# A change to a kernel

A Trainium2 kernel in Tile for eight cores. Each change is traced through the code before it is run; then its result is given, and at the end why.

## The inputs

From the reference program:

~~~python
kernel_name = 'mk_adj_resnorm_d4_adj_256_89f9fb'
~~~

The reference program's inputs, by name, type and shape, before any split over the cores:

~~~text
x: bfloat16 [16, 1024, 256]
adj: bfloat16 [16, 1024, 1024]
L0_gnn_W_q: bfloat16 [256, 256]
L0_gnn_W_k: bfloat16 [256, 256]
L0_gnn_W_v: bfloat16 [256, 256]
L0_gnn_W_e: bfloat16 [8, 1]
L0_gnn_W_o: bfloat16 [256, 256]
L1_gnn_gamma: bfloat16 [256]
L1_gnn_beta: bfloat16 [256]
L1_gnn_W_self: bfloat16 [256, 256]
L1_gnn_W_neigh: bfloat16 [256, 256]
L2_gnn_W_rel: bfloat16 [256, 256]
L2_gnn_b_rel: bfloat16 [256]
L2_gnn_W_root: bfloat16 [256, 256]
L2_gnn_ln_gamma: bfloat16 [256]
L2_gnn_ln_beta: bfloat16 [256]
L3_gnn_eps: bfloat16 [1]
L3_gnn_W1: bfloat16 [256, 512]
L3_gnn_b1: bfloat16 [512]
L3_gnn_W2: bfloat16 [512, 256]
L3_gnn_b2: bfloat16 [256]
~~~

## The kernel

This version passes the check below. Lines that stand in the diff are not repeated here, as marked.

~~~python
from collections import deque
from contextlib import ExitStack
import concourse.bass as bass
from concourse import mybir
from concourse.masks import make_identity
BF = mybir.dt.bfloat16
F32 = mybir.dt.float32
I32 = mybir.dt.int32
ACT = mybir.ActivationFunctionType
ALU = mybir.AluOpType
PSUM = bass.MemoryType.PSUM
BIG = 1e30
# ... lines 13 to 19 stand in the diff
def kernel(tc, ins, outs):
    with ExitStack() as es:
        _body(tc, tc.nc, ins, outs, es)
def _body(tc, nc, ins, outs, es):
    nc.scalar.preload_act_table_set("natural_log_exp_and_others")
    const = es.enter_context(tc.tile_pool(name="const", bufs=1))
    sb = es.enter_context(tc.tile_pool(name="sb", bufs=2))
    small = es.enter_context(tc.tile_pool(name="small", bufs=4))
    ps_ = es.enter_context(tc.tile_pool(name="ps", bufs=1, space=PSUM))
    def bank(shape, dt, tag="mm"):
        return ps_.tile(shape, dt, name=tag, tag=tag, bufs={"sc": 5, "mm": 2, "acc": 1}[tag])
    xnat = [const.tile([128, T, D], BF, name=f"x0_{b}") for b in range(NB)]
    nat = {}
    def load_x(b):
        nc.sync.dma_start(out=xnat[b][:], in_=ins["x"][b].rearrange("(p t) f -> p t f", t=T))
    def load_adj(b, c):
        nat[b, c] = sb.tile([128, 2, 1024], BF, name="nat", tag="nat", bufs=3)
        nc.sync.dma_start(out=nat[b, c][:], in_=ins["adj"][b].rearrange("(p t) j -> p t j", t=T)[:, 2 * c : 2 * c + 2, :])
    def load_w(name, kt, cols, eng, temp=False):
        w = sb.tile([128, kt, cols], BF, name="P", tag="P", bufs=8) if temp else const.tile([128, kt, cols], BF, name="w_" + name)
        eng.dma_start(out=w[:], in_=ins[name].rearrange("(k p) o -> p k o", p=128))
        return w
    load_x(0)
    we_b = const.tile([128, H], BF, name="we_b")
    nc.scalar.dma_start(out=we_b[:], in_=ins["L0_gnn_W_e"].rearrange("h o -> (o h)").partition_broadcast(128))
    wk, wq = (load_w("L0_gnn_W_" + c, 2, D, nc.scalar, True) for c in "kq")
    load_adj(0, 0)
    wv = load_w("L0_gnn_W_v", 2, D, nc.scalar, True)
    load_adj(0, 1)
    wo = load_w("L0_gnn_W_o", 2, D, nc.sync, True)
    load_adj(0, 2)
    warm = sb.tile([128, 512], BF, name="P", tag="P", bufs=8)
    nc.gpsimd.memset(warm[:], 0.0)
    ident = const.tile([128, 128], BF, name="ident")
    make_identity(nc, ident[:])
    pow2 = const.tile([128, H], F32, name="pow2")
    for h in range(H):
        nc.gpsimd.memset(pow2[:, h : h + 1], float(1 << h))
    eps_t = const.tile([128, 1], F32, name="eps_t")
    nc.gpsimd.memset(eps_t[:], EPS)
    vx = [const.tile([128, T, H, HD + 1], BF, name=f"vx{b}") for b in range(NB)]
    for b in range(NB):
        nc.gpsimd.memset(vx[b][:, :, :, HD : HD + 1], 1.0)
    wef = const.tile([128, H], F32, name="wef")
    neg = const.tile([128, H], F32, name="neg")
    sgn = const.tile([128, H], F32, name="sgn")
    mask = const.tile([128, 1], F32, name="mask")
    maski = const.tile([128, 1], I32, name="maski")
    diag = const.tile([128, H, 128], BF, name="diag")
    def edge_weights():
        nc.vector.tensor_copy(out=wef[:], in_=we_b[:])
        nc.vector.tensor_scalar(out=neg[:], in0=wef[:], scalar1=0.0, scalar2=None, op0=ALU.is_lt)
        nc.vector.tensor_scalar(out=sgn[:], in0=neg[:], scalar1=-2.0, scalar2=1.0, op0=ALU.mult, op1=ALU.add)
        nc.vector.tensor_tensor(out=neg[:], in0=neg[:], in1=pow2[:], op=ALU.mult)
        nc.vector.reduce_sum(out=mask[:], in_=neg[:], axis=mybir.AxisListType.X)
        nc.vector.tensor_copy(out=maski[:], in_=mask[:])
        nc.vector.tensor_tensor(out=wef[:], in0=wef[:], in1=sgn[:], op=ALU.mult)
        nc.vector.tensor_scalar(out=wef[:], in0=wef[:], scalar1=1e-20, scalar2=None, op0=ALU.max)
        nc.vector.tensor_tensor(out=wef[:], in0=wef[:], in1=sgn[:], op=ALU.mult)
        for h in range(H):
            nc.vector.tensor_scalar(out=diag[:, h, :], in0=ident[:], scalar1=wef[:, h : h + 1], scalar2=None, op0=ALU.mult)
    def signs(eng, heads):
        v = eng.value_load(maski[0:1, 0:1], min_val=0, max_val=255)
        return {h: eng.snap((v >> h) & 1, min_val=0, max_val=1) for h in heads}
    wT = {}
    def w_transpose(nm, w, eng, tag="sc"):
        ps = bank([128, 2, D], BF, tag)
        for kt in range(2):
            for ot in range(2):
                nc.tensor.transpose(ps[:, kt, ot * 128 : (ot + 1) * 128], w[:, ot, kt * 128 : (kt + 1) * 128], ident[:])
        wT[nm] = const.tile([128, 2, D], BF, name=f"wT{nm}")
        eng(out=wT[nm][:], in_=ps[:])
    adjT = [const.tile([128, T, 1024], BF, name=f"adjT{b}") for b in range(NB)]
    qT = [const.tile([128, 2, 1024], BF, name=f"qT{b}") for b in range(NB)]
    kT = [const.tile([128, 2, 1024], BF, name=f"kT{b}") for b in range(NB)]
    s_in = [const.tile([128, T], F32, name=f"s_in{b}") for b in range(NB)]
    s_out = [const.tile([128, T], F32, name=f"s_out{b}") for b in range(NB)]
    apn = {}
    for b in range(NB):
        nc.gpsimd.memset(s_out[b][:], 0.0)
    xT = [None] * NB
    def cp(e, out, in_):
        (nc.scalar.copy if e == "A" else nc.vector.tensor_copy)(out=out, in_=in_)
    def x_transpose(b, tag, e):
        xT[b] = sb.tile([128, 2, 1024], BF, name="xT", tag="xT", bufs=1)
        for f in range(2):
            ps = bank([128, 1024], BF, tag)
            for t in range(T):
                nc.tensor.transpose(ps[:, t * 128 : (t + 1) * 128], xnat[b][:, t, f * 128 : (f + 1) * 128], ident[:])
            cp(e[f], xT[b][:, f, :], ps[:])
    def proj(b, nm, hg, ih, tag, e):
        dst = (qT if nm == "q" else kT)[b]
        ps = bank([128, 512], F32, tag)
        sl = slice(ih * 512, (ih + 1) * 512)
        for k in range(2):
            nc.tensor.matmul(ps[:], wT[nm][:, k, hg * 128 : (hg + 1) * 128], xT[b][:, k, sl], start=(k == 0), stop=(k == 1))
        if nm == "k":
            cp(e, dst[:, hg, sl], ps[:])
        elif e == "A":
            nc.scalar.mul(out=dst[:, hg, sl], in_=ps[:], mul=HD**-0.5)
        else:
            nc.vector.tensor_scalar(out=dst[:, hg, sl], in0=ps[:], scalar1=HD**-0.5, scalar2=None, op0=ALU.mult)
    def vproj(b, j2, tag, e):
        ps = bank([128, 2, D], F32, tag)
        for u in range(2):
            for k in range(2):
                jt = j2 * 2 + u
                nc.tensor.matmul(ps[:, u, :], xT[b][:, k, jt * 128 : (jt + 1) * 128], wT["v"][:, k, :], start=(k == 0), stop=(k == 1))
        cp(e, vx[b][:, j2 * 2 : j2 * 2 + 2, :, 0:HD], ps[:].rearrange("p u (h d) -> p u h d", d=HD))
    def adj_T(b, c, u, tag, e):
        ps = bank([128, T, 128], BF, tag)
        for tj in range(T):
            nc.tensor.transpose(ps[:, tj, :], nat[b, c][:, u, bass.DynSlice(tj, 128, T)], ident[:])
        t = 2 * c + u
        cp(e, adjT[b][:, :, t * 128 : (t + 1) * 128], ps[:])
    def adj_mask(b, c, u, pool_an):
        if u == 0:
            apn[b, c] = sb.tile([128, 2, T, IB], BF, name="apn", tag="apn", bufs=2)
        src = adjT[b][:, :, (2 * c + u) * 128 : (2 * c + u + 1) * 128]
        us = slice(u * 128, (u + 1) * 128)
        m = sb.tile([128, T, 128], BF, name="msk", tag="msk", bufs=2)
        nc.vector.tensor_scalar(out=m[:], in0=src, scalar1=0.0, scalar2=-BIG, op0=ALU.is_equal, op1=ALU.mult)
        nc.vector.tensor_tensor(out=apn[b, c][:, 0, :, us], in0=src, in1=m[:], op=ALU.add)
        (nc.gpsimd if pool_an else nc.vector).tensor_tensor(out=apn[b, c][:, 1, :, us], in0=src, in1=m[:], op=ALU.subtract)
    def pool_sum(dst, src, n, length):
        t = sb.tile([128, 1024], F32, name="tree", tag="tree", bufs=1)
        v = t[:, 0 : n * length // 2].rearrange("p (n l) -> p n l", n=n)
        half = length // 2
        nc.gpsimd.tensor_tensor(out=v, in0=src[:, :, 0:half], in1=src[:, :, half:length], op=ALU.add)
        while half > 2:
            half //= 2
# ... lines 151 to 169 stand in the diff
    def attention(b):
        pend = deque()
        def av(n):
            while len(pend) > n:
                ib, hg, jp, r, p, acc = pend.popleft()
                for u in range(2):
                    for it in range(2):
                        first = jp == 0 and u == 0 and r == 0 and it == 0
                        last = jp == 3 and u == 1 and r == 3 and it == 1
                        if first:
                            acc.append(bank([128, 2, 4, HD + 1], F32, "acc"))
                        nc.tensor.matmul(acc[0][:, it, r, :], p[:, u, it * 128 : (it + 1) * 128], vx[b][:, jp * 2 + u, hg * 4 + r, :],
                                         start=first, stop=last, skip_group_check=True)
                if jp == 3 and r == 3:
                    w = rs[b][:, ib, hg, :, :]
                    nc.vector.reciprocal(out=w, in_=acc[0][:, :, :, HD])
                    nc.vector.tensor_tensor(out=att[b, ib][:, :, hg * 128 : (hg + 1) * 128].rearrange("p t (h d) -> p t h d", d=HD),
                                            in0=acc[0][:, :, :, 0:HD], in1=w.unsqueeze(3).to_broadcast([128, 2, 4, HD]), op=ALU.mult)
        for ib in range(4):
            isl = slice(ib * IB, (ib + 1) * IB)
            att[b, ib] = sb.tile([128, 2, D], BF, name="att", tag="att", bufs=3)
            for hg in range(2):
                acc = []
                for jp in range(4):
                    j0 = jp * 2
                    lag = len(pend)
                    sc = [None] * 4
                    def bias(r, sel):
                        return apn[b, ib][:, bass.ds(sel[hg * 4 + r], 1), j0 : j0 + 2, :].rearrange("p o j i -> p (o j) i")
                    for r in range(4):
                        sc[r] = bank([128, 2, IB], F32, "sc")
                        if r not in DVE_HEADS[b]:
                            nc.tensor.matmul(sc[r][:], diag[:, hg * 4 + r, :], bias(r, sel_pe), start=True, stop=False, skip_group_check=True)
                        if r < 3:
                            lag -= 1
                            av(max(lag, 2))
                    for u in range(2):
                        for r in range(4):
                            nc.tensor.matmul(sc[r][:, u, :], kT[b][32 * r : 32 * r + 32, hg, (j0 + u) * 128 : (j0 + u + 1) * 128],
                                             qT[b][32 * r : 32 * r + 32, hg, isl], start=(u == 0 and r in DVE_HEADS[b]), stop=(u == 1),
                                             tile_position=(32 * r, 0), skip_group_check=True)
                    av(2)
                    for r in range(4):
                        h = hg * 4 + r
                        if r in DVE_HEADS[b]:
                            nc.vector.scalar_tensor_tensor(out=sc[r][:], in0=bias(r, sel_dve), scalar=wef[:, h : h + 1], in1=sc[r][:], op0=ALU.mult, op1=ALU.add)
                    for r in range(4):
                        p = sb.tile([128, 2, IB], BF, name="P", tag="P", bufs=8)
                        nc.scalar.activation(out=p[:], in_=sc[r][:], func=ACT.Exp)
                        pend.append((ib, hg, jp, r, p, acc))
# ... lines 220 to 268 stand in the diff
            for u in range(2):
# ... lines 270 to 362 stand in the diff
            isl = slice(ih * 512, (ih + 1) * 512)
            ps = bank([128, 512], F32)
            for k in range(2):
                nc.tensor.matmul(ps[:], W["w1"][:, k, m * 128 : (m + 1) * 128], h3[:, k, isl], start=(k == 0), stop=(k == 1))
            if m % 2 == 0:
                nc.scalar.activation(out=hid[ih][:, m, :], in_=ps[:], func=ACT.Relu, bias=W["b1"][:, m : m + 1])
# ... lines 369 to 443 stand in the diff
        W["wn"], W["ws"] = load_w("L1_gnn_W_neigh", 2, D, nc.gpsimd), load_w("L1_gnn_W_self", 2, D, nc.gpsimd)
        def load_vec(name, kt):
            v = const.tile([128, kt], BF, name="v_" + name)
            nc.gpsimd.dma_start(out=v[:], in_=ins[name].rearrange("(k p) -> p k", p=128))
            vf = const.tile([128, kt], F32, name="vf_" + name)
            nc.gpsimd.tensor_copy(out=vf[:], in_=v[:])
            return vf
        W["g1"], W["be1"] = load_vec("L1_gnn_gamma", 2), load_vec("L1_gnn_beta", 2)
        W["wsum"] = const.tile([128, 2, D], BF, name="wsum")
        nc.gpsimd.tensor_tensor(out=W["wsum"][:], in0=W["ws"][:], in1=W["wn"][:], op=ALU.add)
        W["wrel"], W["wroot"] = load_w("L2_gnn_W_rel", 2, D, nc.gpsimd), load_w("L2_gnn_W_root", 2, D, nc.gpsimd)
# ... lines 455 to 465 stand in the diff
        nc.gpsimd.dma_start(out=epsb[:], in_=ins["L3_gnn_eps"][:].partition_broadcast(128))
        eps1 = const.tile([128, 1], F32, name="eps1")
# ... lines 468 to 539 stand in the diff
~~~

## The check

Each version is built for the chip and then run in the instruction-level simulator with its race detector on. The run must end, and the outputs must be finite and agree with the reference within bounds. A version can fail by a data race, a semaphore race, a deadlock, NaN or inf, wrong values, a read of memory that it has not written, or a refusal by the build. The simulator fills memory that was never written with NaN and refuses most reads of bytes that still belong to an earlier tile. Tile gives a tile its slot at its first write; tiles of one tag take their slots in the order in which the code first writes them, while other ready work may be reordered; a deadlock over slots is found when the kernel is built.

## Change 1, to the kernel above

~~~diff
--- before.py
+++ after.py
@@ -13,7 +13,7 @@
 EPS = 1e-5
 NB, T, D, H, HD = 2, 8, 256, 8, 32
 IB = 256
-DVE_HEADS = ((), (3,))
+DVE_HEADS = ((3,), (2, 3))
 def input_shard_spec():
     ax = ("core_a", "core_b", "hbm")
     return {"x": (ax, None, None), "adj": (ax, None, None)}
@@ -151,19 +151,18 @@
             nc.gpsimd.tensor_tensor(out=v[:, :, 0:half], in0=v[:, :, 0:half], in1=v[:, :, half : 2 * half], op=ALU.add)
         nc.gpsimd.tensor_tensor(out=dst, in0=v[:, :, 0], in1=v[:, :, 1], op=ALU.add)
     def degrees(b, c):
-        z2 = small.tile([128, 2], F32, name="dg2", tag="dg2")
-        pool_sum(z2[:], nat[b, c][:], 2, 1024)
-        inv_sqrt(s_in[b][:, 2 * c : 2 * c + 2], z2[:], 1.0, 2)
+        pool_sum(s_in[b][:, 2 * c : 2 * c + 2], nat[b, c][:], 2, 1024)
         z = small.tile([128, T], F32, name="dg", tag="dg")
         pool_sum(z[:], adjT[b][:, :, c * 256 : (c + 1) * 256], T, 256)
         nc.gpsimd.tensor_tensor(out=s_out[b][:], in0=z[:], in1=s_out[b][:], op=ALU.add)
-    def inv_sqrt(dst, src, sg, n):
+    def inv_sqrt(dst, sg, n):
         z = small.tile([128, n], F32, name="z", tag=f"z{n}")
-        nc.vector.tensor_scalar(out=z[:], in0=src, scalar1=0.0, scalar2=None, op0=ALU.is_equal)
-        nc.vector.tensor_tensor(out=dst, in0=src, in1=z[:], op=ALU.add)
+        nc.vector.tensor_scalar(out=z[:], in0=dst, scalar1=0.0, scalar2=None, op0=ALU.is_equal)
+        nc.vector.tensor_tensor(out=dst, in0=dst, in1=z[:], op=ALU.add)
+        nc.vector.tensor_scalar(out=z[:], in0=z[:], scalar1=-sg, scalar2=sg, op0=ALU.mult, op1=ALU.add)
         nc.scalar.activation(out=dst, in_=dst, func=ACT.Ln)
         nc.scalar.activation(out=dst, in_=dst, func=ACT.Exp, scale=-0.5)
-        nc.vector.tensor_scalar(out=z[:], in0=z[:], scalar1=-sg, scalar2=sg, op0=ALU.mult, op1=ALU.add)
+        yield
         nc.vector.tensor_tensor(out=dst, in0=dst, in1=z[:], op=ALU.mult)
     att = {}
     rs = [const.tile([128, 4, 2, 2, 4], F32, name=f"rs{b}") for b in range(NB)]
@@ -220,49 +219,61 @@
                     yield
         av(0)
         yield
-    def ln(y, xo, xh=None, act=False):
+    def ln(y, xo, xh=None):
+        n = 2 if xh is None else 4
         st = small.tile([128, 2, 6], F32, name="st", tag="st")
         mv = small.tile([128, 2, 2], F32, name="mv", tag="mv")
-        rstd = small.tile([128, 2], F32, name="rstd", tag="rstd")
+        ve = small.tile([128, 4], F32, name="ve", tag="ve")
         nmr = small.tile([128, 2], F32, name="nmr", tag="nmr")
         for u in range(2):
             nc.vector.bn_stats(out=st[:, u, :], in_=y[:, u, :])
             nc.vector.bn_aggr(out=mv[:, u, :], in_=st[:, u, :])
-        nc.scalar.activation(out=rstd[:], in_=mv[:, :, 1], func=ACT.Ln, bias=eps_t[:])
-        nc.scalar.activation(out=rstd[:], in_=rstd[:], func=ACT.Exp, scale=-0.5)
-        nc.vector.scalar_tensor_tensor(out=nmr[:], in0=mv[:, :, 0], scalar=-1.0, in1=rstd[:], op0=ALU.mult, op1=ALU.mult)
-        for u in range(2):
-            if act:
-                nc.scalar.activation(out=xo[:, u, :], in_=y[:, u, :], func=ACT.Identity, scale=rstd[:, u : u + 1], bias=nmr[:, u : u + 1])
-            else:
-                nc.vector.tensor_scalar(out=xo[:, u, :], in0=y[:, u, :], scalar1=rstd[:, u : u + 1], scalar2=nmr[:, u : u + 1], op0=ALU.mult, op1=ALU.add)
+        nc.vector.tensor_scalar(out=ve[:, 0:2], in0=mv[:, :, 1], scalar1=EPS, scalar2=None, op0=ALU.add)
         if xh is not None:
-            r2 = small.tile([128, 2], F32, name="r2", tag="r2")
-            nc.vector.tensor_tensor(out=r2[:], in0=rstd[:], in1=rstd[:], op=ALU.mult)
-            nc.vector.tensor_tensor(out=r2[:], in0=r2[:], in1=mv[:, :, 1], op=ALU.mult)
-            nc.scalar.activation(out=r2[:], in_=r2[:], func=ACT.Ln, bias=eps_t[:])
-            nc.scalar.activation(out=r2[:], in_=r2[:], func=ACT.Exp, scale=-0.5)
+            nc.vector.reciprocal(out=ve[:, 2:4], in_=ve[:, 0:2])
+            nc.vector.tensor_tensor(out=ve[:, 2:4], in0=ve[:, 2:4], in1=mv[:, :, 1], op=ALU.mult)
+            nc.vector.tensor_scalar(out=ve[:, 2:4], in0=ve[:, 2:4], scalar1=EPS, scalar2=None, op0=ALU.add)
+        nc.scalar.activation(out=ve[:, 0:n], in_=ve[:, 0:n], func=ACT.Ln)
+        nc.scalar.activation(out=ve[:, 0:n], in_=ve[:, 0:n], func=ACT.Exp, scale=-0.5)
+        yield
+        nc.vector.scalar_tensor_tensor(out=nmr[:], in0=mv[:, :, 0], scalar=-1.0, in1=ve[:, 0:2], op0=ALU.mult, op1=ALU.mult)
+        for u in range(2):
+            nc.vector.tensor_scalar(out=xo[:, u, :], in0=y[:, u, :], scalar1=ve[:, u : u + 1], scalar2=nmr[:, u : u + 1], op0=ALU.mult, op1=ALU.add)
+        if xh is not None:
             for u in range(2):
-                nc.vector.tensor_scalar(out=xh[:, u, :], in0=xo[:, u, :], scalar1=r2[:, u : u + 1], scalar2=None, op0=ALU.mult)
+                nc.vector.tensor_scalar(out=xh[:, u, :], in0=xo[:, u, :], scalar1=ve[:, 2 + u : 3 + u], scalar2=None, op0=ALU.mult)
     class Lazy(dict):
         def __init__(self, tag, shape, bufs):
             self.tag, self.shape, self.bufs = tag, shape, bufs
         def __missing__(self, b):
             self[b] = sb.tile(self.shape, BF, name=self.tag, tag=self.tag, bufs=self.bufs)
             return self[b]
-    x1 = x2 = x3 = xo4 = Lazy("xs", [128, T, D], 2)
-    hT = [Lazy("hT", [128, 2, 1024], 2)] * 2
+    xs = Lazy("xs", [128, T, D], 2)
+    hT = Lazy("hT", [128, 2, 1024], 2)
     us = [Lazy("us", [128, T, D], 3) for _ in range(2)]
     W = {}
+    done = set()
+    chains = []
     def tsl(c):
         return slice(2 * c, 2 * c + 2)
-    def to_T(b, l, c, src, g, be):
+    def new(tag, dt, bufs):
+        return sb.tile([128, 2, D], dt, name=tag, tag=tag, bufs=bufs)
+    def to_T(b, c, src, g, be, e):
         ps = bank([128, 2, 256], BF)
         for f in range(2):
             for u in range(2):
                 nc.tensor.transpose(ps[:, f, u * 128 : (u + 1) * 128], src[:, u, f * 128 : (f + 1) * 128], ident[:])
         for f in range(2):
-            nc.vector.tensor_scalar(out=hT[l][b][:, f, c * 256 : (c + 1) * 256], in0=ps[:, f, :], scalar1=g[:, f : f + 1], scalar2=be[:, f : f + 1], op0=ALU.mult, op1=ALU.add)
+            dst = hT[b][:, f, c * 256 : (c + 1) * 256]
+            if e == "A":
+                nc.scalar.activation(out=dst, in_=ps[:, f, :], func=ACT.Identity, scale=g[:, f : f + 1], bias=be[:, f : f + 1])
+            else:
+                nc.vector.tensor_scalar(out=dst, in0=ps[:, f, :], scalar1=g[:, f : f + 1], scalar2=be[:, f : f + 1], op0=ALU.mult, op1=ALU.add)
+    def weight_mm(ps, b, c, w, start=True, stop=True):
+        for u in range(2):
+            t = 2 * c + u
+            for k in range(2):
+                nc.tensor.matmul(ps[:, u, :], hT[b][:, k, t * 128 : (t + 1) * 128], w[:, k, :], start=start and k == 0, stop=stop and k == 1)
     def post(b, c):
         ps = bank([128, 2, 256], BF)
         for f in range(2):
@@ -270,93 +281,125 @@
                 nc.tensor.transpose(ps[:, f, u * 128 : (u + 1) * 128], att[b, c][:, u, f * 128 : (f + 1) * 128], ident[:])
         aT = sb.tile([128, 2, 256], BF, name="aT", tag="aT")
         nc.vector.tensor_copy(out=aT[:], in_=ps[:])
-        yield
+        isq = inv_sqrt(s_in[b][:, 2 * c : 2 * c + 2], 1.0, 2)
+        next(isq)
+        yield 0.3
         ps = bank([128, 2, D], F32)
         for u in range(2):
             for k in range(2):
                 nc.tensor.matmul(ps[:, u, :], aT[:, k, u * 128 : (u + 1) * 128], wT["o"][:, k, :], start=(k == 0), stop=(k == 1))
-        y = sb.tile([128, 2, D], F32, name="y", tag="y", bufs=2)
+        y, xh = new("y", F32, 2), new("xh", BF, 3)
+        next(isq, None)
         nc.vector.tensor_tensor(out=y[:], in0=ps[:], in1=xnat[b][:, tsl(c), :], op=ALU.add)
-        xh = sb.tile([128, 2, D], BF, name="xh", tag="xh", bufs=3)
-        ln(y, x1[b][:, tsl(c), :], xh)
-        yield
-        to_T(b, 0, c, xh, W["g1"], W["be1"])
-        yield
+        l = ln(y, xs[b][:, tsl(c), :], xh)
+        next(l)
+        yield 0.55
+        next(l, None)
+        yield 0.05
+        to_T(b, c, xh, W["g1"], W["be1"], "D")
+        yield 0.3
         ps = bank([128, 2, D], F32)
-        for u in range(2):
-            for k in range(2):
-                t = 2 * c + u
-                nc.tensor.matmul(ps[:, u, :], hT[0][b][:, k, t * 128 : (t + 1) * 128], W["wn"][:, k, :], start=(k == 0), stop=(k == 1))
+        weight_mm(ps, b, c, W["wn"])
         for u in range(2):
             t = 2 * c + u
             nc.vector.tensor_scalar(out=us[0][b][:, t, :], in0=ps[:, u, :], scalar1=s_in[b][:, t : t + 1], scalar2=None, op0=ALU.mult)
-        yield
-    def layer1(b):
-        inv_sqrt(s_out[b][:], s_out[b][:], -1.0, T)
+        done.add(("post", b, c))
+        yield 0.55
+    def chain1(b, c, ps, w):
+        for u in range(2):
+            t = 2 * c + u
+            nc.vector.scalar_tensor_tensor(out=w[:, u, :], in0=ps[:, u, :], scalar=s_out[b][:, t : t + 1], in1=w[:, u, :], op0=ALU.mult, op1=ALU.add)
+        yield
+        a = new("a", F32, 2)
+        nc.scalar.activation(out=a[:], in_=w[:], func=ACT.Abs)
+        nc.scalar.activation(out=a[:], in_=a[:], func=ACT.Exp, scale=-1.0)
+        nc.scalar.activation(out=a[:], in_=a[:], func=ACT.Ln, bias=1.0)
+        nc.vector.scalar_tensor_tensor(out=w[:], in0=w[:], scalar=0.0, in1=xs[b][:, tsl(c), :], op0=ALU.max, op1=ALU.add)
+        yield
+        y, xh = new("y", F32, 2), new("xh", BF, 3)
+        nc.vector.tensor_tensor(out=y[:], in0=w[:], in1=a[:], op=ALU.add)
+        l = ln(y, xs[b][:, tsl(c), :], xh)
+        next(l)
+        yield
+        next(l, None)
+        yield
+        to_T(b, c, xh, W["g2"], W["be2"], "A")
+        yield
+        ps = bank([128, 2, D], F32)
+        weight_mm(ps, b, c, W["wrel"])
+        nc.scalar.copy(out=us[1][b][:, tsl(c), :], in_=ps[:])
+        done.add(("l1", b, c))
+    def chain2(b, c, ps):
+        y, xx = new("y", F32, 2), new("xx", BF, 2)
+        nc.vector.tensor_scalar(out=xx[:], in0=xs[b][:, tsl(c), :], scalar1=2.0, scalar2=None, op0=ALU.mult)
+        nc.vector.scalar_tensor_tensor(out=y[:], in0=ps[:], scalar=0.0, in1=xx[:], op0=ALU.max, op1=ALU.add)
+        l = ln(y, xs[b][:, tsl(c), :])
+        next(l)
+        yield
+        next(l, None)
+        done.add(("l2", b, c))
+    def chain3(b, c, ps):
+        y = new("y", F32, 2)
+        nc.vector.tensor_tensor(out=y[:], in0=ps[:], in1=xs[b][:, tsl(c), :], op=ALU.add)
+        l = ln(y, xs[b][:, tsl(c), :])
+        next(l)
+        yield
+        next(l, None)
+        done.add(("l3", b, c))
+        if c % 2 == 1:
+            gather(b, c // 2)
+    def all_done(*key):
+        return all(key + (c,) in done for c in range(4))
+    def layers(b):
+        while not all_done("post", b):
+            yield 0
+        isq = inv_sqrt(s_out[b][:], -1.0, T)
+        next(isq)
+        yield 0.05
+        next(isq, None)
         for c in range(4):
-            w = sb.tile([128, 2, D], F32, name="w", tag="w", bufs=2)
+            w = new("w", F32, 3)
             ps = bank([128, 2, D], F32)
-            for u in range(2):
-                t = 2 * c + u
-                for k in range(2):
-                    nc.tensor.matmul(ps[:, u, :], hT[0][b][:, k, t * 128 : (t + 1) * 128], W["wsum"][:, k, :], start=(k == 0), stop=(k == 1))
+            weight_mm(ps, b, c, W["wsum"])
             nc.scalar.copy(out=w[:], in_=ps[:])
-            yield
+            yield 0.55
             ps = bank([128, 2, D], F32)
             for u in range(2):
                 t = 2 * c + u
                 for jt in range(T):
                     nc.tensor.matmul(ps[:, u, :], adjT[b][:, jt, t * 128 : (t + 1) * 128], us[0][b][:, jt, :], start=(jt == 0), stop=(jt == T - 1))
-                yield
-            for u in range(2):
-                t = 2 * c + u
-                nc.vector.scalar_tensor_tensor(out=w[:, u, :], in0=ps[:, u, :], scalar=s_out[b][:, t : t + 1], in1=w[:, u, :], op0=ALU.mult, op1=ALU.add)
-            a = sb.tile([128, 2, D], F32, name="a", tag="a", bufs=2)
-            nc.scalar.activation(out=a[:], in_=w[:], func=ACT.Abs)
-            nc.scalar.activation(out=a[:], in_=a[:], func=ACT.Exp, scale=-1.0)
-            nc.scalar.activation(out=a[:], in_=a[:], func=ACT.Ln, bias=1.0)
-            nc.vector.scalar_tensor_tensor(out=w[:], in0=w[:], scalar=0.0, in1=x1[b][:, tsl(c), :], op0=ALU.max, op1=ALU.add)
-            y = sb.tile([128, 2, D], F32, name="y", tag="y", bufs=2)
-            nc.vector.tensor_tensor(out=y[:], in0=w[:], in1=a[:], op=ALU.add)
-            xh = sb.tile([128, 2, D], BF, name="xh", tag="xh", bufs=3)
-            ln(y, x2[b][:, tsl(c), :], xh)
-            yield
-            to_T(b, 1, c, xh, W["g2"], W["be2"])
-            yield
-            ps = bank([128, 2, D], F32)
-            for u in range(2):
-                t = 2 * c + u
-                for k in range(2):
-                    nc.tensor.matmul(ps[:, u, :], hT[1][b][:, k, t * 128 : (t + 1) * 128], W["wrel"][:, k, :], start=(k == 0), stop=(k == 1))
-            nc.scalar.copy(out=us[1][b][:, tsl(c), :], in_=ps[:])
-            yield
-    def layer2(b):
+                if u == 1:
+                    chains.append(chain1(b, c, ps, w))
+                yield 1.05
+        while not all_done("l1", b):
+            yield 0
         for c in range(4):
-            xx = sb.tile([128, 2, D], BF, name="xx", tag="xx", bufs=2)
-            nc.gpsimd.tensor_tensor(out=xx[:], in0=x2[b][:, tsl(c), :], in1=x2[b][:, tsl(c), :], op=ALU.add)
             ps = bank([128, 2, D], F32)
             for u in range(2):
                 t = 2 * c + u
                 nc.tensor.matmul(ps[:, u, :], one_row[:], W["brel"][:], start=True, stop=False)
                 for k in range(2):
-                    nc.tensor.matmul(ps[:, u, :], hT[1][b][:, k, t * 128 : (t + 1) * 128], W["wroot"][:, k, :], start=False, stop=False)
+                    nc.tensor.matmul(ps[:, u, :], hT[b][:, k, t * 128 : (t + 1) * 128], W["wroot"][:, k, :], start=False, stop=False)
                 for jt in range(T):
                     nc.tensor.matmul(ps[:, u, :], adjT[b][:, jt, t * 128 : (t + 1) * 128], us[1][b][:, jt, :], start=False, stop=(jt == T - 1))
-                yield
-            y = sb.tile([128, 2, D], F32, name="y", tag="y", bufs=2)
-            nc.vector.scalar_tensor_tensor(out=y[:], in0=ps[:], scalar=0.0, in1=xx[:], op0=ALU.max, op1=ALU.add)
-            ln(y, x3[b][:, tsl(c), :])
-            yield
-    def layer3(b):
+                if u == 1:
+                    chains.append(chain2(b, c, ps))
+                yield 1.45
+        while not all_done("l2", b):
+            yield 0
+        x3 = xs[b]
         h3 = sb.tile([128, 2, 1024], BF, name="h3", tag="xT", bufs=1)
         hid = {}
         def agg(ih, f):
             ps = bank([128, 512], F32)
             for jt in range(T):
-                nc.tensor.matmul(ps[:], x3[b][:, jt, f * 128 : (f + 1) * 128], adjT[b][:, jt, ih * 512 : (ih + 1) * 512], start=(jt == 0), stop=False)
+                nc.tensor.matmul(ps[:], x3[:, jt, f * 128 : (f + 1) * 128], adjT[b][:, jt, ih * 512 : (ih + 1) * 512], start=(jt == 0), stop=False)
+                if jt == 3:
+                    yield 1.05
             for u in range(4):
-                nc.tensor.matmul(ps[:, u * 128 : (u + 1) * 128], x3[b][:, ih * 4 + u, f * 128 : (f + 1) * 128], W["eident"][:], start=False, stop=(u == 3))
+                nc.tensor.matmul(ps[:, u * 128 : (u + 1) * 128], x3[:, ih * 4 + u, f * 128 : (f + 1) * 128], W["eident"][:], start=False, stop=(u == 3))
             cp("AD"[f], h3[:, f, ih * 512 : (ih + 1) * 512], ps[:])
+            yield 1.35
         def hidden(ih, m):
             if m == 0:
                 hid[ih] = sb.tile([128, 4, 512], BF, name="hid", tag="hid", bufs=1)
@@ -369,75 +412,36 @@
             else:
                 nc.vector.tensor_scalar(out=hid[ih][:, m, :], in0=ps[:], scalar1=W["b1"][:, m : m + 1], scalar2=0.0, op0=ALU.add, op1=ALU.max)
         def final(c):
-            xb = sb.tile([128, 2, D], F32, name="xb", tag="xb", bufs=2)
-            nc.gpsimd.tensor_tensor(out=xb[:], in0=x3[b][:, tsl(c), :], in1=W["b2"][:].unsqueeze(1).to_broadcast([128, 2, D]), op=ALU.add)
             ps = bank([128, 2, D], F32)
             for u in range(2):
-                t = 2 * c + u
+                nc.tensor.matmul(ps[:, u, :], one_row[:], W["b2"][:], start=True, stop=False)
                 for m in range(4):
-                    nc.tensor.matmul(ps[:, u, :], hid[c // 2][:, m, (t % 4) * 128 : (t % 4 + 1) * 128], W["w2"][:, m, :], start=(m == 0), stop=(m == 3))
-            y = sb.tile([128, 2, D], F32, name="y", tag="y", bufs=2)
-            nc.vector.tensor_tensor(out=y[:], in0=ps[:], in1=xb[:], op=ALU.add)
-            ln(y, xo4[b][:, tsl(c), :])
+                    nc.tensor.matmul(ps[:, u, :], hid[c // 2][:, m, ((2 * c + u) % 4) * 128 : ((2 * c + u) % 4 + 1) * 128], W["w2"][:, m, :], start=False, stop=(m == 3))
+            chains.append(chain3(b, c, ps))
         for args in ((0, 0), (0, 1), (1, 0)):
-            agg(*args)
-            yield
+            yield from agg(*args)
         for m in range(4):
             hidden(0, m)
-            yield
-        agg(1, 1)
-        yield
+            yield 0.55
+        yield from agg(1, 1)
         for c in range(2):
             final(c)
-            yield
-        gather(b, 0)
+            yield 1.3
         for m in range(4):
             hidden(1, m)
-            yield
+            yield 0.55
         for c in range(2, 4):
             final(c)
-            yield
-        gather(b, 1)
-        yield
+            yield 1.3
     dst = outs[0].rearrange("(r b) (p t) f -> b p r (t f)", b=NB, t=T)
     def gather(b, hf):
         ev = sb.tile([128, 8, 4 * D], BF, name="ev", tag="ev", bufs=1)
         with tc.collective(replica_groups=[list(range(8))], shared_outs=[ev[:]], sems=1) as cc:
             (recv,) = cc.sems
-            n = cc.remote_dma_broadcast_einops(ev[:], xo4[b][:, hf * 4 : hf * 4 + 4, :].rearrange("p t f -> p (t f)"), remote_sem=recv, repeat="R p f -> S p R f")
+            n = cc.remote_dma_broadcast_einops(ev[:], xs[b][:, hf * 4 : hf * 4 + 4, :].rearrange("p t f -> p (t f)"), remote_sem=recv, repeat="R p f -> S p R f")
             cc.wait_inc(recv, n, acquire=[ev[:]])
         for q in range(2):
             nc.sync.dma_start(out=dst[b][:, 4 * q : 4 * q + 4, hf * 4 * D : (hf + 1) * 4 * D], in_=ev[:, 4 * q : 4 * q + 4, :])
-    with tc.manual_schedule(engines={mybir.EngineType.PE, mybir.EngineType.Activation, mybir.EngineType.DVE}):
-        for _ in range(11):
-            ps = bank([128, 512], F32, "mm")
-            nc.tensor.matmul(ps[:], warm[:, 0:128], warm[:], start=True, stop=True)
-        edge_weights()
-        x_transpose(0, "sc", "DA")
-        w_transpose("k", wk, nc.scalar.copy)
-        w_transpose("q", wq, nc.vector.tensor_copy)
-        proj(0, "k", 0, 0, "sc", "A")
-        proj(0, "q", 0, 0, "sc", "D")
-        adj_T(0, 0, 0, "sc", "A")
-        adj_mask(0, 0, 0, False)
-        adj_T(0, 0, 1, "sc", "A")
-        adj_mask(0, 0, 1, False)
-        proj(0, "k", 0, 1, "sc", "A")
-        w_transpose("v", wv, nc.scalar.copy)
-        sel_pe = signs(nc.tensor, range(H))
-        vproj(0, 0, "mm", "A")
-        vproj(0, 1, "mm", "A")
-        proj(0, "q", 1, 0, "mm", "D")
-        proj(0, "k", 1, 0, "mm", "A")
-        vproj(0, 2, "mm", "A")
-        vproj(0, 3, "mm", "D")
-        proj(0, "k", 1, 1, "mm", "D")
-        w_transpose("o", wo, nc.scalar.copy, "mm")
-    dve_h = set(DVE_HEADS[0]) | set(DVE_HEADS[1])
-    sel_dve = signs(nc.vector, [h for h in range(H) if h % 4 in dve_h])
-    def rest0():
-        yield from call(proj, 0, "q", 0, 1, "mm", "D")
-        yield from call(proj, 0, "q", 1, 1, "mm", "D")
     one_row = const.tile([128, 128], BF, name="one_row")
     def load_rest():
         load_x(1)
@@ -455,11 +459,10 @@
         W["w1"], W["w2"] = load_w("L3_gnn_W1", 2, 512, nc.gpsimd), load_w("L3_gnn_W2", 4, D, nc.gpsimd)
         W["g2"], W["be2"] = load_vec("L2_gnn_ln_gamma", 2), load_vec("L2_gnn_ln_beta", 2)
         W["b1"] = load_vec("L3_gnn_b1", 4)
-        W["b2"] = const.tile([128, D], BF, name="b2")
-        nc.gpsimd.dma_start(out=W["b2"][:], in_=ins["L3_gnn_b2"][:].partition_broadcast(128))
-        W["brel"] = const.tile([128, D], BF, name="brel")
-        nc.gpsimd.memset(W["brel"][:], 0.0)
-        nc.gpsimd.dma_start(out=W["brel"][0:1, :], in_=ins["L2_gnn_b_rel"][:].unsqueeze(0))
+        for key, name in (("b2", "L3_gnn_b2"), ("brel", "L2_gnn_b_rel")):
+            W[key] = const.tile([128, D], BF, name=key)
+            nc.gpsimd.memset(W[key][:], 0.0)
+            nc.gpsimd.dma_start(out=W[key][0:1, :], in_=ins[name][:].unsqueeze(0))
         nc.gpsimd.memset(one_row[:], 0.0)
         nc.gpsimd.memset(one_row[0:1, :], 1.0)
         epsb = const.tile([128, 1], BF, name="epsb")
@@ -468,72 +471,88 @@
         nc.gpsimd.tensor_scalar(out=eps1[:], in0=epsb[:], scalar1=1.0, scalar2=None, op0=ALU.add)
         W["eident"] = const.tile([128, 128], BF, name="eident")
         nc.gpsimd.tensor_scalar(out=W["eident"][:], in0=ident[:], scalar1=eps1[:], scalar2=None, op0=ALU.mult)
-    def call(fn, *a):
+    es.enter_context(tc.manual_schedule(engines={mybir.EngineType.PE, mybir.EngineType.Activation, mybir.EngineType.DVE, mybir.EngineType.Pool}))
+    for _ in range(11):
+        ps = bank([128, 512], F32, "mm")
+        nc.tensor.matmul(ps[:], warm[:, 0:128], warm[:], start=True, stop=True)
+    edge_weights()
+    x_transpose(0, "sc", "DA")
+    w_transpose("k", wk, nc.scalar.copy)
+    w_transpose("q", wq, nc.vector.tensor_copy)
+    proj(0, "k", 0, 0, "sc", "A")
+    proj(0, "q", 0, 0, "sc", "D")
+    for u in range(2):
+        adj_T(0, 0, u, "sc", "A")
+        adj_mask(0, 0, u, False)
+    proj(0, "k", 0, 1, "sc", "A")
+    w_transpose("v", wv, nc.scalar.copy)
+    sel_pe = signs(nc.tensor, range(H))
+    dve_h = set(DVE_HEADS[0]) | set(DVE_HEADS[1])
+    sel_dve = signs(nc.vector, [h for h in range(H) if h % 4 in dve_h])
+    vproj(0, 0, "mm", "A")
+    vproj(0, 1, "mm", "A")
+    proj(0, "q", 1, 0, "mm", "D")
+    proj(0, "k", 1, 0, "mm", "A")
+    vproj(0, 2, "mm", "A")
+    vproj(0, 3, "mm", "D")
+    proj(0, "k", 1, 1, "mm", "D")
+    degrees(0, 0)
+    load_rest()
+    load_adj(0, 3)
+    def after(step, gen):
+        while state["step"] < step:
+            yield 0
+        yield from gen
+    def unit(cost, fn, *a):
         fn(*a)
-        yield
-    def seq(*gens):
-        for g in gens:
-            yield from g
+        yield cost
     def prep_chunk(b, c):
         for u in range(2):
-            yield from call(adj_T, b, c, u, "mm", "D")
-            adj_mask(b, c, u, True)
-        yield from call(degrees, b, c)
-        if b == 0:
-            load_adj(1, c)
+            adj_T(b, c, u, "mm", "D")
+            yield 0.55
+            adj_mask(b, c, u, False)
+            if u:
+                degrees(b, c)
+                n = 4 * b + c + 3
+                if n < 8:
+                    load_adj(n // 4, n % 4)
+            yield 0.05
+    def rest0():
+        yield from unit(0.55, proj, 0, "q", 0, 1, "mm", "D")
+        yield from unit(0.55, proj, 0, "q", 1, 1, "mm", "D")
+        yield from unit(0.3, w_transpose, "o", wo, nc.vector.tensor_copy, "mm")
     def prep_x1():
-        yield from call(x_transpose, 1, "mm", "DD")
+        yield from unit(1.05, x_transpose, 1, "mm", "DD")
         for nm in "kq":
             for hg in range(2):
                 for ih in range(2):
-                    yield from call(proj, 1, nm, hg, ih, "mm", "D")
+                    yield from unit(0.55, proj, 1, nm, hg, ih, "mm", "D")
         for j2 in range(4):
-            yield from call(vproj, 1, j2, "mm", "D")
-    queue = deque()
-    def background(n):
-        while n > 0 and queue:
-            try:
-                next(queue[0])
-                n -= 1
-            except StopIteration:
-                queue.popleft()
-    def run(att_gen, steps, per):
-        acc = 0.0
-        for _ in range(steps):
-            next(att_gen, None)
-            acc += per
-            background(int(acc))
-            acc -= int(acc)
-    load_rest()
-    a0, a1 = attention(0), attention(1)
-    queue.extend([call(load_adj, 0, 3), prep_chunk(0, 1), rest0(), call(degrees, 0, 0), call(load_adj, 1, 0)])
-    run(a0, 8, 1.1)
-    background(100)
-    queue.extend([prep_chunk(0, 2), prep_x1()])
-    run(a0, 2, 1.25)
-    queue.appendleft(post(0, 0))
-    run(a0, 6, 1.25)
-    queue.appendleft(prep_chunk(0, 3))
-    run(a0, 2, 2.0)
-    queue.appendleft(post(0, 1))
-    queue.append(prep_chunk(1, 0))
-    run(a0, 8, 2.0)
-    queue.appendleft(post(0, 2))
-    run(a0, 7, 2.0)
-    background(100)
-    queue.extend([post(0, 3), prep_chunk(1, 1), layer1(0)])
-    run(a1, 8, 2.2)
-    queue.appendleft(prep_chunk(1, 2))
-    run(a1, 2, 2.2)
-    queue.appendleft(post(1, 0))
-    queue.extend([layer2(0), layer3(0)])
-    run(a1, 6, 2.2)
-    queue.appendleft(prep_chunk(1, 3))
-    run(a1, 2, 2.2)
-    queue.appendleft(post(1, 1))
-    run(a1, 8, 2.2)
-    queue.appendleft(post(1, 2))
-    run(a1, 7, 2.2)
-    for _ in seq(post(1, 3), layer1(1), layer2(1), layer3(1)):
-        background(1)
-    background(1000)
+            yield from unit(0.55, vproj, 1, j2, "mm", "D")
+    state = {"step": 0}
+    tasks = [after(8 * (4 * b + c - 1), prep_chunk(b, c)) for b in range(NB) for c in range(4) if b + c] + [rest0()]
+    tasks += [after(8 * (4 * b + c + 1) + 2, post(b, c)) for b in range(NB) for c in range(4)]
+    tasks += [after(6, prep_x1()), layers(0), layers(1)]
+    def tick(budget):
+        for ch in list(chains):
+            if next(ch, "end") == "end":
+                chains.remove(ch)
+        left = budget
+        for t in list(tasks):
+            while left > 0:
+                c = next(t, None)
+                if c is None:
+                    tasks.remove(t)
+                    break
+                if c == 0:
+                    break
+                left -= c
+        return left
+    credit = 0.0
+    for b in range(NB):
+        for _ in attention(b):
+            state["step"] += 1
+            credit = min(credit + (0.75, 1.5)[b], 3.0)
+            credit = tick(credit)
+    while tasks or chains:
+        tick(1.0)
~~~

### Trace

1. Hunks in order.
- `DVE_HEADS` goes from `((), (3,))` to `((3,), (2, 3))`, so more score heads take their bias on VectorE.
- `degrees`/`inv_sqrt`: raw sums land in `s_in`, and `inv_sqrt` becomes a generator.
- `ln` becomes a generator using `ve` [128,4]. `Lazy` is reduced to `xs` and `hT`. `to_T` is reworked, and `weight_mm` and `new` are added.
- `post`, `chain1..3` and `layers` now yield costs; tags y(2), xh(3), w(3), a(2), xx(2), and PSUM tag mm(2).
- `final` adds `b2` by a ones-row matmul, and `b2` becomes zero-filled with row 0 loaded.
- The early manual block becomes one `tc.manual_schedule` over PE, Activation, DVE and Pool, entered on `es` and so lasting to the end.
- The driver becomes `state["step"]`, `after(...)`, `tick` and `credit`, placing prep, post and layers work. This touches apn(2), att(3) and nat(3).

2. `DVE_HEADS`. For a head in the set, the first kq matmul has `start=(u == 0 and ...)`, and the u=1 matmul goes to other columns with clear bits, so it overwrites. `sel_dve` is built from the union {2,3}, giving h in {2,3,6,7}, and batch 0 needs only 3 and 7. Covered.

3. `inv_sqrt`. `next(isq)` runs to the `yield`, and `next(isq, None)` runs the multiply. For zero degree, z becomes 1, dst becomes 1, and the factor is sg·(1−1)=0. `s_in` is summed by `degrees` before `post` reads it, because prep tasks come first. The values hold.

4. `ln`. `ve[:, 2:4]` = var/(var+eps)+eps is the old second variance. With `xh` None, n=2, so only written columns are read. Holds.

5. `b2`. `one_row` has row 0 equal to 1 and the rest 0, and `W["b2"]` is zero-filled before row 0 arrives. The matmul gives b2 on every row, and `start=True` opens each u range after the previous one is complete. Holds.

6. PSUM tag mm, two slots. `layers` holds one bank across the yield between u=0 and u=1, and a finished one waits for its chain. Can an older chain's `to_T` starve? The waiting bank is read by VectorE (`scalar_tensor_tensor ... in0=ps[:, u, :]`), while `to_T(..., "A")` is drained by ScalarE. VectorE reaches its read without `to_T`, so a slot comes free.

7. nat, three slots. `load_adj(0, 3)` follows `degrees(0, 0)`. Then n = 4b+c+3 gives (1,0) after (0,1), up to (1,3) after (1,0). Each load follows the last reader of the slot it takes.

8. The step counter. `attention` yields once per (ib, hg, jp), 32 times, and once more after `av(0)`: 33 per batch. Batch 0 covers steps 1–33, with chunk ib at 8·ib+1 to 8·ib+8. Batch 1 starts at step 34, so its chunk 0 spans 34–41, chunk 1 spans 42–49, chunk 2 spans 50–57 and chunk 3 spans 58–65. The thresholds `8 * (4 * b + c - 1)` count 32 steps for batch 0. Does the difference of one matter?

9. apn, two slots, batch 0. `prep_chunk(0,2)` may start in the tick after step 8, when chunk 0 has issued all its `bias` reads. `prep_chunk(1,1)` starts at 32, after chunk 3 of batch 0. Both are exact.

10. apn, batch 1. `prep_chunk(1,2)` is allowed at step 40, while (1,0) and (1,1) hold both slots. Step 41 (hg=1, jp=3) still reads `apn[1, 0]`, on TensorE for r=0,1 and on VectorE for r=2,3. Does `adj_mask(1,2,0)` run in tick 40? That needs credit above 0.55, since `adj_T` costs 0.55 first.

11. Credit, batch 0. `prep_x1`, which totals 7.65, ends its charges at step 21 with left −0.40. Credit is 1.85 at 24, where prep(1,0) takes 1.2. It is 2.15 at 26, where post(0,2) takes 1.75 and leaves 0.40. It reaches the cap of 3 at 30. prep(1,1) at 32 leaves 1.80, and step 33 gives 2.55.

12. Credit, batch 1.
- Step 34: capped at 3. post(0,3) 1.75, then layers(0) 0.05, 0.55, 1.05, left −0.40.
- 35: 1.10, charges 1.05, 0.55, left −0.50.
- 36: 1.00, 1.05, left −0.05.
- 37: 1.45, 1.05, 0.55, left −0.15.
- 38: 1.35, 1.05, 1.05, left −0.75.
- 39: 0.75, 0.55, 1.05, left −0.85.
- 40: 0.65. prep(1,2) is first in line: `adj_T` takes 0.55, 0.10 remains, so `adj_mask(1,2,0)` is issued.

Cross-check: 3 + 6·1.5 = 12, and spent before tick 40 is 1.80 + 7.95 + 1.60 = 11.35, leaving 0.65.

13. Consequence. The VectorE write `out=apn[b, c][:, 0, :, us]` needs a third apn slot. (1,1) has all its readers ahead. (1,0) is released only after step 41's reads, including `nc.vector.scalar_tensor_tensor(... in0=bias(r, sel_dve) ...)`. VectorE is in the manual schedule, so its order is the code's order and that read stands behind the blocked write. VectorE waits on itself. Before the change, attention and prep were outside the manual block, and prep(1,2) was queued after `run(a1, 8, ...)`.

14. The same offset at `post`. After each step `pend` keeps r=2,3 of the previous step plus four new entries, so the r=3 entry of step 41 is popped in step 43. `after(42, post(1,0))` has credit 1.40 at tick 42: tick 41 had 1.00, spent 0.05 and 1.05, leaving −0.10. It transposes `att[1,0]` for f=1 before the hg=1 columns are written. That slot served an earlier att tile, so this would take that tile's old values if the program ran. It is a second fault, met only in simulation.

15. The remaining `layers(0)`/`layers(1)` overlap: layers(1) waits for post(1,3) at step 66. By a rough cost count layers(0) is by then in its last layer, which has no zero yields, so two half-filled banks do not meet.

16. Weighing. The apn slot cycle is met while building, on the fixed order of VectorE. The early att read is certain too, but comes later. The forecast is a deadlock over slots, reported by the build. The residual doubt is how strictly the manual schedule keeps that order; if it were looser, the version would fail by the att read instead.

Verdict before the run: it deadlocks (chance of passing: 4 in 100).

### Result

The version deadlocked.

~~~text
concourse.bass_interp.DeadlockException: Deadlock detected!
Tile apn_2739 (needed by I-2742, InstTensorTensor from kernel.py::142) is waiting for a slot of tag 'apn' (without tag= or offset=, a tile's tag is its name) of pool 'sb' (bufs=2); all of that tag's slots are held by apn_1749, apn_2184.
Tile mm_2794 (needed by I-2795, InstMatmult from kernel.py::276) is waiting for a slot of tag 'mm' (without tag= or offset=, a tile's tag is its name) of pool 'ps' (bufs=2); all of that tag's slots are held by mm_2651, mm_2744.
If the tiles on a line above must be live at the same time, raise bufs= for their tag or give some of them another tag.
Core 0, ins I-2743, InstTensorTensor from kernel.py::143 deadlocked waiting for instruction I-2742, InstTensorTensor from kernel.py::142 to start in instruction I-2743
Core 0, ins I-2753, InstTensorCopy from kernel.py::102 deadlocked waiting for instruction I-2743, InstTensorTensor from kernel.py::143 to start in instruction I-2753
Core 0, ins I-2784, InstTensorScalarPtr from kernel.py::214 deadlocked waiting for instruction I-2753, InstTensorCopy from kernel.py::102 to start in instruction I-2784
Core 0, ins I-2785, InstTensorScalarPtr from kernel.py::214 deadlocked waiting for instruction I-2784, InstTensorScalarPtr from kernel.py::214 to start in instruction I-2785
Core 0, ins I-2791, InstActivation from kernel.py::217 deadlocked waiting for instruction I-2784, InstTensorScalarPtr from kernel.py::214 to complete in instruction I-2791
Core 0, ins I-2793, InstActivation from kernel.py::217 deadlocked waiting for instruction I-2785, InstTensorScalarPtr from kernel.py::214 to complete in instruction I-2793
Core 0, ins I-2793, InstActivation from kernel.py::217 deadlocked waiting for instruction I-2791, InstActivation from kernel.py::217 to start in instruction I-2793
Core 0, ins I-2796, InstMatmult from kernel.py::276 deadlocked waiting for instruction I-2795, InstMatmult from kernel.py::276 to start in instruction I-2796
[cut]
~~~

## Trying a fix

Steps 8, 10, 12 and 13 found it: `apn_2739` is (1,2); `apn_1749` and `apn_2184` are (1,0) and (1,1). I-2742 blocks line 214's reads; the `mm` line follows. Batch 1 thresholds need the 33rd yield, and step 14's `post` slip has the same cure.

~~~diff
--- before.py
+++ after.py
@@ -531,6 +531,6 @@
             yield from unit(0.55, vproj, 1, j2, "mm", "D")
     state = {"step": 0}
-    tasks = [after(8 * (4 * b + c - 1), prep_chunk(b, c)) for b in range(NB) for c in range(4) if b + c] + [rest0()]
-    tasks += [after(8 * (4 * b + c + 1) + 2, post(b, c)) for b in range(NB) for c in range(4)]
+    tasks = [after(8 * (4 * b + c - 1) + b, prep_chunk(b, c)) for b in range(NB) for c in range(4) if b + c] + [rest0()]
+    tasks += [after(min(8 * (4 * b + c + 1) + 2 + b, 66), post(b, c)) for b in range(NB) for c in range(4)]
     tasks += [after(6, prep_x1()), layers(0), layers(1)]
     def tick(budget):
~~~

Prep (1,2) starts at 41 and (1,3) at 49, after the last reads of their slots; post(1,0) starts at 43, after the last average. Without the cap, post(1,3) would wait for step 67 while the counter stops at 66. Recounted credits keep `mm`, `y`, `xh` and `w` within their slots, and layers(0) is in its last layer at 66. A race or tolerance fault hidden so far remains possible. Chance of passing: 82 in 100.

The patched version passed the check.

The run confirms that moving the batch 1 thresholds by one cures the apn cycle, though the patched version was not run on a chip. It does not test the `post` half or the cap at 66 alone. Chunks (1,0) and (1,1) also start a step later, at 25 and 33, where 24 and 32 were already safe, so for those two the shift is not needed. Counting steps per batch in the driver loop is another place, if post(1,3) can still start.

## Why change 1 failed

A manually ordered engine cannot pass a write whose slot is freed only by its own later read. The rule follows from the change's `tc.manual_schedule` over VectorE and from the message. Before the change the attention and prep code stood outside the manual block, and batch 1's chunk 2 was queued by hand after `run(a1, 8, ...)`, so no threshold had to count the yield after `av(0)`.

On a chip. The build stops while the instructions are being ordered, so no program exists and nothing reaches a chip.

The trace in hindsight. The forecast was right. Steps 8, 10, 12 and 13 decided it, and the recounted credits agree, 0.65 at tick 40 included. Step 12 stops early: after `adj_mask`, 0.05 remains, so `adj_T(1,2,1)` is issued too, and its bank waits for a drain behind the blocked write. Step 6 asked only about `to_T` and missed mm banks stuck behind a blocked VectorE. Step 1 is loose in saying that `Lazy` is reduced to `xs` and `hT`: `us` stays a `Lazy` as well, which changes nothing here. Step 1 is wrong that `chain1..3` yield costs: their `yield` lines are bare, and `tick` advances every chain once without a charge. The credit count of steps 11 and 12 charges nothing for them and stands.

The result settles the doubt in step 16 about how strictly the order is kept. Step 14's early read of `att[1, 0]` holds by the code but was never met in a run. The patched version lacks it, since post(1,0) opens at 43, when the last entry of chunk 0 has been popped. Step 15 rests on a rough cost guess; the pass fits it but does not prove the count.

To carry over. When a generator's yields drive a step counter that gates slot reuse, count every yield, the trailing one included, against the constant in the thresholds, and check that the counter can still reach the last threshold. On an engine under a manual schedule, check that the last read of the old slot is issued before the write that needs it.
